# A change to a kernel

A Trainium2 kernel in raw Bass. Each change is traced through the code before it is run; then its result is given, and at the end why.

## The kernel

This version passes the check below. Parts that the changes do not touch are left out, as marked.

~~~python
from contextlib import ExitStack
import numpy as np
import concourse.bass as bass
from concourse import mybir
ALU = mybir.AluOpType
ACT = mybir.ActivationFunctionType
AX = mybir.AxisListType
RMAX = bass.bass_isa.ReduceOp.max
F32 = mybir.dt.float32
F16 = mybir.dt.float16
I32 = mybir.dt.int32
U32 = mybir.dt.uint32
U8 = mybir.dt.uint8
P = 128
N = 12500
D = 256
NE = 200000
NX = 8
F = 1024
CAP = -(-5 * N // (4 * NX))
DK = D // P
# ... lines 22 to 24 left out
QT = 4
QN = QT * P
NQ = -(-N // QN)
NB = NQ * QT
ET = -(-NE // P)
EFULL = NE // P
ETAIL = NE - EFULL * P
GT = 8
RG = 4
NG = -(-ET // (GT * RG)) * RG
EP = NG * GT
PAD_DST = NB * P - QN + 255
SLOTS = QN * -(-CAP // QN)
SG = SLOTS // QN
ROW = D + 12
R5 = 5
X_SCALE, W_SCALE, MID_SCALE = 2.0 ** 10, 2.0 ** 8, 2.0 ** 4
# ... lines 42 to 44 left out
assert NQ % R5 == 0 and NG % RG == 0 and D == 2 * P and PAD_DST >= N
def walk(engine, stages, count, ring):
# ... lines 47 to 52 left out
    with engine.Fori(1, count // ring - 1) as it:
        for j in range(ring):
            for stage, lag in stages:
                stage(it * ring + j - lag, (j - lag) % ring, it if j >= lag else it - 1)
    for s in range(count - ring, count + max(lag for _, lag in stages)):
        step(s)
def wait_count(engine, sem, value, register, step=1):
    if isinstance(value, int):
        engine.wait_ge(sem, value)
    else:
        engine.wait_ge(sem, register)
        engine.reg_add(register, register, step)
def counter(engine, name, start):
    register = engine.alloc_register(name)
    engine.reg_mov(register, start)
    return register
def at(q, n=1):
    return bass.ds(q * n, n)
def kernel_program(nc, x, src, dst, src_tail, dst_tail, eps, W1, b1, W2, b2, gamma, beta, gate_w, gate_b,
                   w1, xb1, w2, xb2, out):
    table = nc.dram_tensor("table", (NB * P, 2 * D), F16, kind="Internal").ap()
    buf = nc.dram_tensor("slot_rows", (NX * SLOTS, ROW), F32, kind="Internal").ap()
    with ExitStack() as whole:
        def keep(name, shape, dt):
            return whole.enter_context(nc.sbuf_tensor(name, shape, dt))
# ... lines 78 to 80 left out
        with ExitStack() as gnn:
            def hold(name, shape, dt):
                return gnn.enter_context(nc.sbuf_tensor(name, shape, dt))
            nodes = hold("nodes", [P, NQ, QT * D], F32)
            src_all = hold("src_all", [P, EP], I32)
            dst_all = hold("dst_all", [P, EP], F32)
            ctl = hold("ctl", [P, NG], I32)
            base = hold("base", [P, NB], F32)
            iota = hold("iota", [P, P], F16)
            stats = hold("stats", [P, DK, NQ * 6], F32)
            W1s = hold("W1s", [P, DK, H1], F32)
            W2s = hold("W2s", [P, H1C, D], F32)
            b1s = hold("b1s", [P, H1C], F32)
            b2s = hold("b2s", [P, DK], F32)
            gam = hold("gam", [P, DK], F32)
            bet = hold("bet", [P, DK], F32)
            stage_norm(nc, x, src, dst, src_tail, dst_tail, eps, W1, b1, W2, b2, gamma, beta, table,
                       ident, onesf, epsc, nodes, src_all, dst_all, ctl, base, iota, W1s, W2s, b1s, b2s, gam, bet)
            stage_edges(nc, table, buf, ident, nodes, src_all, dst_all, ctl, base, iota, stats, W1s, W2s, b1s, b2s)
            stage_route(nc, x, gate_w, gate_b, buf, out, ident, onesf, epsc, nodes, stats, gam, bet)
        stage_experts(nc, buf, w1, xb1, w2, xb2, out, ident)
def stage_norm(nc, x, src, dst, src_tail, dst_tail, eps, W1, b1, W2, b2, gamma, beta, table,
               ident, onesf, epsc, nodes, src_all, dst_all, ctl, base, iota, W1s, W2s, b1s, b2s, gam, bet):
    with ExitStack() as ctx:
        def sb(name, shape, dt):
            return ctx.enter_context(nc.sbuf_tensor(name, shape, dt))
        def sem(name):
            return ctx.enter_context(nc.semaphore(name))
        xin = sb("n_xin", [P, R5, QT, D], F32)
        pair = sb("n_pair", [P, R5, QT, 2 * D], F16)
# ... lines 111 to 119 left out
        ext = sb("n_ext", [P, 2, NG], F32)
        low_of = sb("n_low_of", [P, NG], F32)
        allx = sb("n_allx", [P, 2, NG], F32)
        blki = sb("n_blki", [P, 2, NG], I32)
        blks = sb("n_blks", [P, 2, NG], I32)
        sfx = sb("n_sfx", [P, 2, NG + 128], F32)
        sfi = sb("n_sfi", [P, NG], I32)
        sfs = sb("n_sfs", [P, NG], I32)
        packed = sb("n_packed", [P, 2, NG], F32)
        s_x = [sem(f"n_x{j}") for j in range(R5)]
        s_tab = [sem(f"n_tab{j}") for j in range(R5)]
        s_pad, s_src, s_dst, s_w, s_eps = sem("n_pad"), sem("n_src"), sem("n_dst"), sem("n_w"), sem("n_eps_in")
        s_self, s_epsc, s_const, s_id = sem("n_self"), sem("n_epsc"), sem("n_const"), sem("n_id")
        s_stat, s_var, s_std, s_rst, s_xn = sem("n_stat"), sem("n_var"), sem("n_std"), sem("n_rst"), sem("n_xn")
        s_hi, s_term, s_lo = sem("n_hi"), sem("n_term"), sem("n_lo")
        s_ext, s_all, s_rng = sem("n_ext_s"), sem("n_all"), sem("n_rng")
        with nc.Block() as block:
            @block.sync
            def _(sp):
                def load(q, j, rnd):
# ... lines 140 to 142 left out
                    if isinstance(q, int) and q == NQ - 1:
                        sp.dma_start(xin[:, j, 0, :], x[q * QN:q * QN + P, :]).then_inc(s_x[j], 16)
                        sp.dma_start(xin[0:N - q * QN - P, j, 1, :], x[q * QN + P:N, :]).then_inc(s_x[j], 16)
                    else:
                        sp.dma_start(xin[:, j, :, :],
                                     x[at(q, QN), :].rearrange("(t p) d -> p t d", p=P)).then_inc(s_x[j], 16)
                def store(q, j, rnd):
                    sp.wait_ge(s_lo, q + 1)
                    sp.dma_start(table[at(q, QN), :].rearrange("(t p) d -> p t d", p=P),
# ... lines 152 to 160 left out
                sp.dma_start(src_all[:, 0:EFULL], src).then_inc(s_src, 16)
                sp.dma_start(src_all[0:ETAIL, EFULL:EFULL + 1], src_tail).then_inc(s_src, 16)
                with sp.Fori(1, NQ // R5 - 1) as it:
                    for j in range(R5):
                        store(it * R5 + j - R5, j, it - 1)
                        load(it * R5 + j, j, it)
# ... lines 167 to 175 left out
            def _(pool):
                nc.gpsimd.memset(src_all[:, EFULL:EP], 0).then_inc(s_pad, 1)
                nc.gpsimd.memset(dsti[:, EFULL:EP], PAD_DST).then_inc(s_pad, 1)
                nc.gpsimd.memset(epsl[:, :], EPS / X_SCALE**2).then_inc(s_epsc, 1)
# ... lines 180 to 189 left out
                def term(q, j, rnd):
                    wait_count(pool, s_xn, q + 1, normed)
                    nc.gpsimd.tensor_tensor(nodes[:, at(q), :].rearrange("p a b -> p (a b)"),
# ... lines 193 to 200 left out
                normed = counter(pool, "n_normed", R5 + 1)
# ... lines 202 to 206 left out
            def _(act):
                act.dma_start(W1s[:, :, :], W1.rearrange("(k p) f -> p k f", p=P)).then_inc(s_w, 16)
                act.dma_start(W2s[:, :, :], W2.rearrange("(k p) f -> p k f", p=P)).then_inc(s_w, 16)
# ... lines 210 to 212 left out
                def std(q, j, rnd):
                    act.wait_ge(s_var, q + 1)
                    nc.scalar.activation(sd[:, j, :], mv[:, j, :, 1], ACT.Sqrt, scale=1.0 / X_SCALE**2,
# ... lines 216 to 230 left out
            def _(dve):
                dve.wait_ge(s_eps, 16)
                nc.vector.tensor_scalar(selfs[:, :], epsb[:, :], 1.0, 1.0 / X_SCALE, ALU.add,
                                        ALU.mult).then_inc(s_self, 1)
                stat_seen = counter(dve, "n_stat_seen", R5 + 1)
# ... lines 236 to 252 left out
                                                   in1=rsl[:, j, :], op0=ALU.mult, op1=ALU.mult).then_inc(s_rst, 1)
                def low(q, j, rnd):
                    dve.wait_ge(s_hi, q + 1)
                    nc.vector.tensor_tensor(pair[:, j, :, D:2 * D], xin[:, j, :, :], pair[:, j, :, 0:D],
                                            ALU.subtract).then_inc(s_lo, 1)
                def ranges(q, j, rnd):
                    if not isinstance(q, int):
                        return
                    if q == 3:
                        dve.wait_ge(s_dst, 32)
                        nc.vector.tensor_copy(dst_all[:, :], dsti[:, :]).then_inc(s_rng, 1)
                        dve.wait_ge(s_rng, 1)
                        by_group = dst_all[:, :].rearrange("p (g t) -> p g t", t=GT)
                        nc.vector.tensor_reduce(low_of[:, :], by_group, AX.X, ALU.min).then_inc(s_ext, 1)
                        nc.vector.tensor_reduce(ext[:, 1, :], by_group, AX.X, ALU.max).then_inc(s_ext, 1)
                        dve.wait_ge(s_ext, 2)
                        nc.vector.tensor_scalar(ext[:, 0, :], low_of[:, :], -1.0, None, ALU.mult).then_inc(s_ext, 1)
                    if q == NQ - R5:
                        link = [1]
                        def then(ins):
                            link[0] += 1
                            ins.then_inc(s_rng, 1)
                            dve.wait_ge(s_rng, link[0])
                        dve.wait_ge(s_all, 1)
                        nc.vector.tensor_scalar(blki[:, 0, :], allx[:, 0, :], -1.0, None, ALU.mult).then_inc(s_rng, 1)
                        nc.vector.tensor_copy(blki[:, 1, :], allx[:, 1, :]).then_inc(s_rng, 1)
                        link[0] += 2
                        dve.wait_ge(s_rng, link[0])
                        then(nc.vector.tensor_scalar(blks[:, :, :], blki[:, :, :], 7, None, ALU.arith_shift_right))
                        then(nc.vector.memset(sfx[:, :, :], float(NB)))
                        then(nc.vector.tensor_copy(sfx[:, 0, 0:NG - 1], blks[:, 0, 1:NG]))
                        for k in range(8):
                            then(nc.vector.tensor_tensor(sfx[:, (k + 1) % 2, 0:NG], sfx[:, k % 2, 0:NG],
                                                         sfx[:, k % 2, 1 << k:(1 << k) + NG], ALU.min))
                        then(nc.vector.tensor_copy(sfi[:, :], sfx[:, 0, 0:NG]))
                        then(nc.vector.tensor_scalar(sfs[:, :], sfi[:, :], 2, None, ALU.arith_shift_right))
                        then(nc.vector.tensor_scalar(packed[:, 0, :], blks[:, 1, :], 128.0, 128.0, ALU.mult, ALU.add))
                        then(nc.vector.scalar_tensor_tensor(out=packed[:, 1, :], in0=sfs[:, :], scalar=16384.0,
                                                            in1=packed[:, 0, :], op0=ALU.mult, op1=ALU.add))
                        nc.vector.tensor_tensor(ctl[:, :], packed[:, 1, :], blks[:, 0, :], ALU.add)
                walk(dve, [(stat, 0), (norm, 1), (low, 2), (ranges, 0)], NQ, R5)
def stage_edges(nc, table, buf, ident, nodes, src_all, dst_all, ctl, base, iota, stats, W1s, W2s, b1s, b2s):
    with ExitStack() as ctx:
        def sb(name, shape, dt):
            return ctx.enter_context(nc.sbuf_tensor(name, shape, dt))
        def psum(name, shape, dt):
# ... lines 299 to 318 stand in the diff
            sem("e_hrow_s"), sem("e_turn"), sem("e_hT_s"), sem("e_up_s"), sem("e_mid_s"), sem("e_down_s"),
            sem("e_h2"))
        blocks_of = nodes[:, :, :].rearrange("p q (t d) -> p (q t) d", d=D)
# ... lines 322 to 347 stand in the diff
                                bass.IndirectOffsetOnAxis(ap=idx[:, r, t:t + 1], axis=0)).then_inc(s_got[r], 16)
            @block.tensor
            def _(pe):
                turn = pe.alloc_register("turn")
                done = pe.alloc_register("done")
                pe.reg_mov(turn, 1)
                made = pe.alloc_register("made")
                pe.reg_mov(done, 0)
                pe.reg_mov(made, 0)
                pe.sem_inc(s_free, RG)
                pe.sem_inc(s_turn, 1)
                def transposes(q):
                    pe.wait_ge(s_hrow, q + 1)
                    for k in range(DK):
                        for t in range(QT):
                            ins = nc.tensor.transpose(turned[:, k, t * P:(t + 1) * P],
                                                      hrow[:, t, k * P:(k + 1) * P], ident[:, :])
                    ins.then_inc(s_turn, 1)
                def products(q):
                    pe.wait_ge(s_hT, q + 1)
                    for c in range(H1C):
                        if c >= 2:
                            pe.wait_ge(s_mid, q * H1C + c - 1)
                        for k in range(DK):
                            ins = nc.tensor.matmul(up[:, c % 2, :], W1s[:, k, c * P:(c + 1) * P], hT[:, k, :],
                                                   start=(k == 0), stop=(k == DK - 1))
                        ins.then_inc(s_up, 1)
# ... lines 375 to 381 stand in the diff
                    return nc.s_assert_within(number, 0, NQ - 1,
                                              skip_runtime_bounds_check_because="stage_norm packs it")
                with pe.Fori(0, NG // RG) as it:
                    for r in range(RG):
                        word = pe.value_load(ctl[0:1, at(it * RG + r)], min_val=0, max_val=1 << 20)
                        first = pe.snap(word % 128)
                        end = pe.snap((word // 128) % 128)
# ... lines 389 to 406 stand in the diff
                                with pe.If(number > 0):
                                    products(quad(pe.snap(made)))
                                    pe.reg_add(made, made, 1)
                                transposes(quad(number))
                        pe.reg_mov(done, whole)
                products(NQ - 1)
            @block.scalar
            def _(act):
                def mlp(q):
                    act.wait_ge(s_turn, q + 2)
                    nc.scalar.activation(hT[:, :, :], turned[:, :, :], ACT.Identity).then_inc(s_hT, 1)
                    for c in range(H1C):
                        act.wait_ge(s_up, q * H1C + c + 1)
                        nc.scalar.activation(mid[:, c, :], up[:, c % 2, :], ACT.Relu,
                                             bias=b1s[:, c:c + 1]).then_inc(s_mid, 1)
# ... lines 422 to 428 stand in the diff
            @block.vector
            def _(dve):
# ... lines 431 to 449 stand in the diff
                    for c in range(DK):
                        nc.vector.bn_stats(stats[:, c, at(q, 6)], nodes[:, at(q), c * QN:c * QN + width].rearrange(
                            "p a b -> p (a b)"))
                def quad(number):
                    return nc.s_assert_within(number, 0, NQ - 1,
                                              skip_runtime_bounds_check_because="stage_norm packs it")
                def block_no(register):
                    return at(nc.s_assert_within(dve.snap(register), 0, NB - 1,
                                                 skip_runtime_bounds_check_because="stage_norm packs it"))
                with dve.Fori(0, NG // RG) as it:
                    for r in range(RG):
                        word = dve.value_load(ctl[0:1, at(it * RG + r)], min_val=0, max_val=1 << 20)
                        first = dve.snap(word % 128)
# ... lines 463 to 489 stand in the diff
                                nc.vector.tensor_scalar(hrow[:, :, :].rearrange("p t d -> p (t d)"),
                                                        nodes[:, at(q), :].rearrange("p a b -> p (a b)"),
                                                        1.0, None, ALU.mult).then_inc(s_hrow, 1)
                                with dve.If(number > 1):
                                    batch_stats(quad(dve.snap(measured)))
                                    dve.reg_add(measured, measured, 1)
                            dve.wait_ge(s_flush, flushed)
                            dve.reg_add(flushed, flushed, 1)
                        dve.reg_mov(done, whole)
                batch_stats(NQ - 2)
                batch_stats(NQ - 1, N - (NQ - 1) * QN)
def stage_route(nc, x, gate_w, gate_b, buf, out, ident, onesf, epsc, nodes, stats, gam, bet):
    with ExitStack() as ctx:
        def sb(name, shape, dt):
            return ctx.enter_context(nc.sbuf_tensor(name, shape, dt))
        def psum(name, shape, dt):
            return ctx.enter_context(nc.psum_tensor(name, shape, dt))
        def sem(name):
            return ctx.enter_context(nc.semaphore(name))
        bnv = sb("r_bnv", [P, DK, 2], F32)
        bns = sb("r_bns", [P, DK], F32)
        bnr = sb("r_bnr", [P, DK], F32)
        scale = sb("r_scale", [P, DK], F32)
        ms = sb("r_ms", [P, DK], F32)
        shift = sb("r_shift", [P, DK], F32)
        gw = sb("r_gw", [P, DK, NX], F32)
        gb = sb("r_gb", [P, NX], F32)
        tri = sb("r_tri", [P, P], F32)
        rev = sb("r_rev", [P, NX], F32)
        node1 = sb("r_node1", [P, NB], F32)
        xin = sb("r_xin", [P, R5, QT, D], F32)
        row = sb("r_row", [P, R5, QT, ROW], F32)
        hbn = sb("r_hbn", [P, DK, QN], F32)
        xn = sb("r_xn", [P, QT, D], F32)
        xT = sb("r_xT", [P, DK, QN], F32)
        st = sb("r_st", [P, R5, QT, 6], F32)
        mv = sb("r_mv", [P, R5, QT, 2], F32)
        sd = sb("r_sd", [P, R5, QT], F32)
        lg = sb("r_lg", [P, QT, NX], F32)
        mx = sb("r_mx", [P, QT], F32)
        cand = sb("r_cand", [P, QT, NX], F32)
        best = sb("r_best", [P, QT], F32)
        hot = sb("r_hot", [P, QT, NX], F32)
        seen = sb("r_seen", [P, QT + 1, NX], F32)
        mine = sb("r_mine", [P, QT, NX], F32)
        pos = sb("r_pos", [P, QT], F32)
# ... lines 536 to 540 left out
        turned = psum("r_turned", [P, QT, D], F32)
        back = psum("r_back", [P, DK, QN], F32)
        logit = psum("r_logit", [P, QT, NX], F32)
        count = psum("r_count", [P, QT, NX], F32)
        s_gw, s_const, s_tri, s_rows, s_bn = sem("r_gw_s"), sem("r_const"), sem("r_tri_s"), sem("r_rows"), sem("r_bn")
        s_bnsd = sem("r_bnsd")
        s_x = [sem(f"r_x{j}") for j in range(R5)]
        s_out = [sem(f"r_out{j}") for j in range(R5)]
        s_scat = [sem(f"r_scat{j}") for j in range(R5)]
        s_hbn, s_turn, s_x2, s_var, s_std, s_rstd, s_xn, s_back, s_xT, s_logit = (
            sem("r_hbn_s"), sem("r_turn"), sem("r_x2_s"), sem("r_var"), sem("r_std"), sem("r_rstd"), sem("r_xn_s"),
            sem("r_back_s"), sem("r_xT_s"), sem("r_logit_s"))
        s_stat, s_hotv, s_hot, s_count, s_slotv, s_slot, s_node = (
            sem("r_stat"), sem("r_hotv"), sem("r_hot_s"), sem("r_count_s"), sem("r_slotv"), sem("r_slot_s"),
            sem("r_node_s"))
        with nc.Block() as block:
            @block.sync
            def _(sp):
                sp.dma_start(gw[:, :, :], gate_w.rearrange("(k p) e -> p k e", p=P)).then_inc(s_gw, 16)
                sp.dma_start(gb[:, :], gate_b.unsqueeze(0).broadcast_to((P, NX))).then_inc(s_gw, 16)
                def load(q, j, rnd):
                    if not (isinstance(rnd, int) and rnd == 0):
                        sp.wait_ge(s_x2, q - R5 + 1)
                    if isinstance(q, int) and q == NQ - 1:
                        sp.dma_start(xin[:, j, 0, :], x[q * QN:q * QN + P, :]).then_inc(s_x[j], 16)
                        sp.dma_start(xin[0:N - q * QN - P, j, 1, :], x[q * QN + P:N, :]).then_inc(s_x[j], 16)
                    else:
                        sp.dma_start(xin[:, j, :, :],
                                     x[at(q, QN), :].rearrange("(t p) d -> p t d", p=P)).then_inc(s_x[j], 16)
                def store(q, j, rnd):
                    sp.wait_ge(s_x2, q + 1)
                    if isinstance(q, int) and q == NQ - 1:
                        sp.dma_start(out[q * QN:q * QN + P, :], row[:, j, 0, 0:D]).then_inc(s_out[j], 16)
                        sp.dma_start(out[q * QN + P:N, :], row[0:N - q * QN - P, j, 1, 0:D]).then_inc(s_out[j], 16)
                    else:
                        sp.dma_start(out[at(q, QN), :].rearrange("(t p) d -> p t d", p=P),
                                     row[:, j, :, 0:D]).then_inc(s_out[j], 16)
# ... lines 578 to 581 left out
            def _(pool):
                ready = counter(pool, "r_ready", R5 + 1)
                nc.gpsimd.memset(row[:, :, :, D + 3:D + 4], 0.0).then_inc(s_rows, 1)
                nc.gpsimd.memset(seen[:, :, :], 0.0).then_inc(s_const, 1)
                nc.gpsimd.iota(rev[:, :], pattern=[[-1, NX]], base=NX, channel_multiplier=0,
# ... lines 587 to 591 left out
                bound = pool.to_reg(NX * SLOTS - 1)
                def scatter(q, j, rnd):
                    wait_count(pool, s_slot, q + 1, ready)
                    for t in range(QT):
                        pool.indirect_dma_start(
                            buf, bass.IndirectOffsetOnAxis(ap=slots[:, j, t:t + 1], axis=0), row[:, j, t, :], None,
# ... lines 598 to 603 left out
            def _(pe):
                def turn(q, j, rnd):
# ... lines 606 to 608 left out
                    for t in range(QT):
                        for k in range(DK):
# ... lines 611 to 613 left out
                def turn_back(q, j, rnd):
# ... lines 615 to 617 left out
                    for k in range(DK):
                        for t in range(QT):
                            ins = nc.tensor.transpose(back[:, k, t * P:(t + 1) * P],
                                                      xn[:, t, k * P:(k + 1) * P], ident[:, :])
                    ins.then_inc(s_back, 1)
                def gate(q, j, rnd):
# ... lines 624 to 626 left out
                    for t in range(QT):
                        for k in range(DK):
                            ins = nc.tensor.matmul(logit[:, t, :], xT[:, k, t * P:(t + 1) * P], gw[:, k, :],
                                                   start=(k == 0), stop=(k == DK - 1))
                    ins.then_inc(s_logit, 1)
                def counts(q, j, rnd):
# ... lines 633 to 635 left out
                    nc.tensor.matmul(count[:, :, :], tri[:, :], hot[:, :, :], start=True, stop=False)
# ... lines 637 to 640 left out
                walk(pe, [(counts, 4), (turn, 1), (gate, 3), (turn_back, 2)], NQ, R5)
            @block.scalar
            def _(act):
# ... lines 644 to 646 left out
                def norm(q, j, rnd):
                    if not (isinstance(q, int) and q == 0):
                        act.wait_ge(s_turn, q)
                    for k in range(DK):
                        ins = nc.scalar.activation(
                            hbn[:, k, :], nodes[:, at(q), k * QN:(k + 1) * QN].rearrange("p a b -> p (a b)"),
                            ACT.Identity, bias=shift[:, k:k + 1], scale=scale[:, k:k + 1])
                    ins.then_inc(s_hbn, 1)
                def rows(q, j, rnd):
# ... lines 656 to 658 left out
                    for t in range(QT):
                        ins = nc.scalar.activation(xn[:, t, :], row[:, j, t, 0:D], ACT.Identity,
                                                   bias=row[:, j, t, D + 1:D + 2], scale=row[:, j, t, D:D + 1])
# ... lines 662 to 665 left out
                def columns(q, j, rnd):
# ... lines 667 to 669 left out
                    nc.scalar.activation(xT[:, :, :], back[:, :, :], ACT.Identity).then_inc(s_xT, 1)
                walk(act, [(columns, 3), (rows, 2), (norm, 0), (std, 1)], NQ, R5)
            @block.vector
            def _(dve):
                for k in range(DK):
# ... lines 675 to 687 left out
                stat_seen = counter(dve, "r_stat_seen", R5)
                def add(q, j, rnd):
# ... lines 690 to 697 left out
                    nc.vector.tensor_tensor(row[:, j, :, 0:D], turned[:, :, :], xin[:, j, :, :],
                                            ALU.add).then_inc(s_x2, 1)
                    dve.wait_ge(s_x2, q + 1)
                    for t in range(QT):
                        ins = nc.vector.bn_stats(st[:, j, t, :], row[:, j, t, 0:D])
# ... lines 703 to 707 left out
                def norm(q, j, rnd):
                    dve.wait_ge(s_std, q + 1)
                    nc.vector.reciprocal(row[:, j, :, D], sd[:, j, :]).then_inc(s_rstd, 1)
                    dve.wait_ge(s_rstd, q * 2 + 1)
                    nc.vector.scalar_tensor_tensor(out=row[:, j, :, D + 1], in0=mv[:, j, :, 0], scalar=-1.0,
                                                   in1=row[:, j, :, D], op0=ALU.mult, op1=ALU.mult
                                                   ).then_inc(s_rstd, 1)
                def pick(q, j, rnd):
                    CH = 10
                    def then(k, ins):
                        ins.then_inc(s_hotv, 1)
                        dve.wait_ge(s_hotv, q * CH + k)
# ... lines 720 to 722 left out
                    then(1, nc.vector.tensor_tensor(lg[:, :, :], logit[:, :, :],
                                                    gb[:, :].unsqueeze(1).broadcast_to((P, QT, NX)), ALU.add))
                    then(2, nc.vector.tensor_reduce(mx[:, :], lg[:, :, :], AX.X, ALU.max))
                    then(3, nc.vector.tensor_tensor(row[:, j, :, D + 4:ROW], lg[:, :, :],
                                                    mx[:, :].unsqueeze(2).broadcast_to((P, QT, NX)), ALU.subtract))
                    then(4, nc.vector.scalar_tensor_tensor(
                        out=cand[:, :, :], in0=row[:, j, :, D + 4:ROW], scalar=0.0,
                        in1=rev[:, :].unsqueeze(1).broadcast_to((P, QT, NX)), op0=ALU.is_ge, op1=ALU.mult))
                    then(5, nc.vector.tensor_reduce(best[:, :], cand[:, :, :], AX.X, ALU.max))
                    nc.vector.tensor_tensor(hot[:, :, :], rev[:, :].unsqueeze(1).broadcast_to((P, QT, NX)),
                                            best[:, :].unsqueeze(2).broadcast_to((P, QT, NX)),
                                            ALU.is_equal).then_inc(s_hotv, 1)
                    then(7, nc.vector.tensor_copy(seen[:, 0, :], seen[:, QT, :]))
                    for t in range(QT - 1):
                        then(8 + t, nc.vector.tensor_tensor(seen[:, t + 1, :], seen[:, t, :], hot[:, t, :], ALU.add))
                    nc.vector.tensor_tensor(seen[:, QT, :], seen[:, QT - 1, :], hot[:, QT - 1, :],
                                            ALU.add).then_inc(s_hot, 1)
                def place(q, j, rnd):
                    CH = 7
                    def then(k, ins):
                        ins.then_inc(s_slotv, 1)
                        dve.wait_ge(s_slotv, q * CH + k)
                    dve.wait_ge(s_count, q + 1)
                    dve.wait_ge(s_hot, q + 1)
                    then(1, nc.vector.tensor_tensor(mine[:, :, :], count[:, :, :], hot[:, :, :], ALU.mult))
                    then(2, nc.vector.tensor_reduce(pos[:, :], mine[:, :, :], AX.X, ALU.add))
                    then(3, nc.vector.scalar_tensor_tensor(out=slot[:, :], in0=best[:, :], scalar=-float(SLOTS),
# ... lines 750 to 752 left out
                    then(5, nc.vector.tensor_scalar(pad[:, :], node1[:, at(q, QT)], float(N), SKIP, ALU.is_gt,
                                                    ALU.mult))
                    nc.vector.tensor_scalar(row[:, j, :, D + 2], node1[:, at(q, QT)], 1.0, None,
                                            ALU.mult).then_inc(s_slotv, 1)
                    then(7, nc.vector.scalar_tensor_tensor(out=slot2[:, :], in0=slot[:, :],
                                                           scalar=float(NX * SLOTS - 1), in1=over[:, :],
                                                           op0=ALU.add, op1=ALU.add))
                    nc.vector.tensor_tensor(slots[:, j, :], slot2[:, :], pad[:, :], ALU.add).then_inc(s_slot, 1)
                walk(dve, [(place, 4), (add, 1), (pick, 3), (norm, 1)], NQ, R5)
def stage_experts(nc, buf, w1, xb1, w2, xb2, out, ident):
    with ExitStack() as ctx:
        def sb(name, shape, dt):
            return ctx.enter_context(nc.sbuf_tensor(name, shape, dt))
        def psum(name, shape, dt):
            return ctx.enter_context(nc.psum_tensor(name, shape, dt))
        def sem(name):
            return ctx.enter_context(nc.semaphore(name))
        NS = NX * SG
        R8 = 2 * SG
        RR = 4
        MB = 4
        w1f = sb("x_w1f", [P, DK, F], F32)
        w2f = sb("x_w2f", [P, FC, D], F32)
        b1f = sb("x_b1f", [P, FC], F32)
        w1h = sb("x_w1h", [P, 2, DK, F], F16)
        w1l = sb("x_w1l", [P, 2, DK, F], F16)
        w2h = sb("x_w2h", [P, 2, FC, D], F16)
        w2l = sb("x_w2l", [P, 2, FC, D], F16)
        b1s = sb("x_b1s", [P, 2, FC], F32)
        b2s = sb("x_b2s", [P, 2, D], F32)
        row = sb("x_row", [P, RR, QT, ROW], F32)
        xn = sb("x_xn", [P, QT, D], F32)
        xTh = sb("x_xTh", [P, 2, DK, QN], F16)
        xTl = sb("x_xTl", [P, 2, DK, QN], F16)
        midf = sb("x_midf", [P, MB, QN], F32)
        midh = sb("x_midh", [P, 2, FC, QN], F16)
        midl = sb("x_midl", [P, 2, FC, QN], F16)
        ex = sb("x_ex", [P, QT, NX], F32)
# ... lines 791 to 800 left out
        first_row = sb("x_first_row", [1, NX, SG], F32)
        taken = sb("x_taken", [1, NX, SG], F32)
        groups = sb("x_groups", [1, NX // 2, 2], F32)
        words = sb("x_words", [1, NX // 2], I32)
        turned = psum("x_turned", [P, DK, QN], F32)
        up = psum("x_up", [P, MB, QN], F32)
        down = psum("x_down", [P, QT, D], F32)
        s_row = [sem(f"x_row{j}") for j in range(RR)]
        s_scat = [sem(f"x_scat{j}") for j in range(RR)]
        s_zero, s_first, s_groups, s_w, s_whi, s_split = (
            sem("x_zero"), sem("x_first"), sem("x_groups_s"), sem("x_w"), sem("x_whi"), sem("x_split"))
        s_xn, s_turn, s_xT, s_xlo, s_up, s_mid, s_mlo, s_down, s_exp, s_meta, s_yv, s_res = (
            sem("x_xn_s"), sem("x_turn"), sem("x_xT_s"), sem("x_xlo"), sem("x_up_s"), sem("x_mid_s"), sem("x_mlo"),
            sem("x_down_s"), sem("x_exp"), sem("x_meta"), sem("x_yv"), sem("x_res_s"))
# ... lines 815 to 818 left out
        def group_counts(engine):
            word = engine.alloc_register("round_word")
            engine.wait_ge(s_groups, 3)
            def take(s, j, rnd):
                if j == 0:
                    engine.reg_mov(word, engine.value_load(words[0:1, at(rnd)], min_val=0, max_val=63))
            def branch(own, j, work, skip):
                if j == 0:
                    engine.reg_mov(own, word)
                used = engine.snap(engine.snap(own) % 8) if j < SG else engine.snap(engine.snap(own) // 8)
# ... lines 829 to 833 left out
        with nc.Block() as block:
            @block.sync
            def _(sp):
                def weights(s, j, rnd):
                    e = expert(j, rnd)
                    if j % SG or (isinstance(s, int) and e + 1 >= NX):
# ... lines 840 to 845 left out
                def fetch(e, h):
                    sp.dma_start(w1f[:, :, :], w1[at(e), :, :].rearrange("a (k p) f -> p (a k) f", p=P)).then_inc(s_w, 16)
                    sp.dma_start(w2f[:, :, :], w2[at(e), :, :].rearrange("a (k p) d -> p (a k) d", p=P)).then_inc(s_w, 16)
                    with nc.allow_non_contiguous_dma(reason="small vector"):
                        sp.dma_start(b1f[:, :], xb1[at(e), :].rearrange("a (c p) -> p (a c)", p=P)).then_inc(s_w, 16)
                    sp.dma_start(b2s[:, h, :], xb2[at(e), :].broadcast_to((P, D))).then_inc(s_w, 16)
                def load(s, j, rnd):
                    if not (isinstance(s, int) and s < RR):
                        sp.wait_ge(s_res, s - RR + 1)
                    sp.dma_start(row[:, j % RR, :, :],
                                 buf[at(s, QN), :].rearrange("(t p) d -> p t d", p=P)).then_inc(s_row[j % RR], 16)
                with nc.allow_non_contiguous_dma(reason="one word of the first slot of each group"):
                    sp.dma_start(first_row[:, :, :], buf.rearrange("(e g n) d -> n e g d", g=SG, n=QN)[0:1, :, :, D + 2]
# ... lines 859 to 862 left out
            def _(pool):
                take, branch = group_counts(pool)
                lows = pool.alloc_register("lows_word")
                ready = counter(pool, "x_ready", R8 + 1 - 3)
# ... lines 867 to 887 left out
                nc.gpsimd.memset(res[:, :, :, :], 0.0).then_inc(s_zero, 1)
# ... lines 889 to 892 left out
            def _(pe):
                take, branch = group_counts(pe)
                ups = pe.alloc_register("ups_word")
                downs = pe.alloc_register("downs_word")
                def turn(s, j, rnd):
# ... lines 898 to 900 left out
                    for k in range(DK):
# ... lines 902 to 905 left out
                def product_up(s, j, rnd):
                    h = j // SG
                    def work():
                        pe.wait_ge(s_split, expert(j, rnd) + 1)
                        pe.wait_ge(s_xlo, s + 1)
                        for c in range(FC):
# ... lines 912 to 914 left out
                            passes = [(w, x, k) for k in range(DK) for w, x in ((w1h, xTh), (w1h, xTl), (w1l, xTh))]
                            for n, (w, x, k) in enumerate(passes):
                                ins = nc.tensor.matmul(up[:, c % MB, :], w[:, h, k, cols], x[:, j % 2, k, :],
# ... lines 918 to 924 left out
                def product_down(s, j, rnd):
                    h = j // SG
                    def work():
# ... lines 928 to 930 left out
                        for t in range(QT):
# ... lines 932 to 934 left out
                            for n, (m, w, k) in enumerate(passes):
                                ins = nc.tensor.matmul(down[:, t, :], m[:, j % 2, k, rows], w[:, h, k, :],
# ... lines 937 to 943 left out
                walk(pe, [(take, 0), (turn, 0), (product_up, 1), (product_down, 2)], NS, R8)
            @block.scalar
            def _(act):
                take, branch = group_counts(act)
                mids = act.alloc_register("mids_word")
                def columns(s, j, rnd):
# ... lines 950 to 952 left out
                    nc.scalar.activation(xTh[:, j % 2, :, :], turned[:, :, :], ACT.Identity,
                                         scale=X_SCALE).then_inc(s_xT, 1)
                def expo(s, j, rnd):
# ... lines 956 to 958 left out
                    nc.scalar.activation(ex[:, :, :], row[:, j % RR, :, D + 4:ROW], ACT.Exp).then_inc(s_exp, 1)
                def hidden(s, j, rnd):
                    h = j // SG
                    def work():
# ... lines 963 to 965 left out
                        for c in range(FC):
# ... lines 967 to 969 left out
                            for m in (midf[:, c % MB, :], midh[:, j % 2, c, :]):
                                ins = nc.scalar.activation(m, up[:, c % MB, :], ACT.Relu, bias=b1s[:, h, c:c + 1],
                                                           scale=MID_SCALE / (X_SCALE * W_SCALE))
# ... lines 973 to 993 left out
            def _(dve):
# ... lines 995 to 1042 left out
                def finish(s, j, rnd):
                    r = j % RR
                    def then(k, ins):
                        ins.then_inc(s_yv, 1)
                        dve.wait_ge(s_yv, s * 7 + k)
# ... lines 1048 to 1073 left out
                dve.wait_ge(s_zero, 1)
# ... lines 1075 to 1091 left out
    ins, aps = {}, {}
# ... lines 1093 to 1099 left out
~~~

## The check

Each version is built for the chip and then run in the instruction-level simulator with its race detector on. The run must end, and the outputs must be finite and agree with the reference within bounds. A version can fail by a data race, a semaphore race, a deadlock, NaN or inf, wrong values, a read of memory that it has not written, or a refusal by the build. The simulator fills memory that was never written with NaN and refuses most reads of bytes that still belong to an earlier tile.

## Change 1, to the kernel above

~~~diff
--- before.py
+++ after.py
@@ -299,20 +299,22 @@
             return ctx.enter_context(nc.psum_tensor(name, shape, dt))
         def sem(name):
             return ctx.enter_context(nc.semaphore(name))
+        HR = 4
+        LAG = 2
         ZR = 8
         got = sb("e_got", [P, RG, GT, 2 * D], F16)
         idx = sb("e_idx", [P, RG, GT], I32)
-        hot = sb("e_hot", [P, 2, GT, P], F16)
+        hot = sb("e_hot", [P, HR, GT, P], F16)
         hrow = sb("e_hrow", [P, QT, D], F32)
         hT = sb("e_hT", [P, DK, QN], F32)
         mid = sb("e_mid", [P, H1C, QN], F32)
         zero = sb("e_zero", [P, ZR * ROW], F32)
-        sums = psum("e_sums", [P, 2, 2 * D], F32)
+        sums = psum("e_sums", [P, HR, 2 * D], F32)
         turned = psum("e_turned", [P, DK, QN], F32)
         up = psum("e_up", [P, 2, QN], F32)
-        down = psum("e_down", [P, DK, QN], F32)
         s_flush = sem("e_flush")
-        s_free, s_idx, s_zero, s_zeroed = sem("e_free"), sem("e_idx_s"), sem("e_zero_s"), sem("e_zeroed")
+        s_free, s_zero, s_zeroed = sem("e_free"), sem("e_zero_s"), sem("e_zeroed")
+        s_idx = [sem(f"e_idx{h}") for h in range(2)]
         s_got = [sem(f"e_got{r}") for r in range(RG)]
         s_hot, s_sum, s_add = sem("e_hot_s"), sem("e_sum"), sem("e_add")
         s_hrow, s_turn, s_hT, s_up, s_mid, s_down, s_h2 = (
@@ -322,26 +324,37 @@
         with nc.Block() as block:
             @block.sync
             def _(sp):
+                ZERO = NX * SLOTS // (P * ZR)
+                def indices(n, h):
+                    sp.dma_start(idx[:, 2 * h:2 * h + 2, :],
+                                 src_all[:, at(n * 2 + h, 2 * GT)]).then_inc(s_idx[h], 16)
+                def next_indices(it):
+                    for h in range(2):
+                        for r in range(2 * h, 2 * h + 2):
+                            sp.wait_ge(s_got[r], it * (16 * GT) + 16 * GT)
+                        indices(it + 1, h)
+                for h in range(2):
+                    indices(0, h)
                 sp.wait_ge(s_zero, 1)
-                with sp.Fori(0, NX * SLOTS // (P * ZR)) as c:
-                    sp.wait_ge(s_got[0], c * (16 * GT) + 16 * GT)
-                    sp.dma_start(buf[at(c, P * ZR), :].rearrange("(p r) d -> p (r d)", p=P),
+                with sp.Fori(0, ZERO) as it:
+                    next_indices(it)
+                    sp.dma_start(buf[at(it, P * ZR), :].rearrange("(p r) d -> p (r d)", p=P),
                                  zero[:, :]).then_inc(s_zeroed, 16)
-                sp.wait_ge(s_zeroed, 16 * (NX * SLOTS // (P * ZR)))
+                with sp.Fori(ZERO, NG // RG - 1) as it:
+                    next_indices(it)
+                sp.wait_ge(s_zeroed, 16 * ZERO)
             @block.gpsimd
             def _(pool):
-                free = pool.alloc_register("free")
-                have = pool.alloc_register("have")
-                pool.reg_mov(free, 1)
-                pool.reg_mov(have, 1)
+                free = counter(pool, "free", 1)
+                have = [counter(pool, f"have{h}", 16) for h in range(2)]
                 nc.gpsimd.memset(zero[:, :], 0.0).then_inc(s_zero, 1)
-                with pool.Fori(0, NG // RG) as it:
+                with pool.Fori(0, NG // RG):
                     for r in range(RG):
+                        if r % 2 == 0:
+                            pool.wait_ge(s_idx[r // 2], have[r // 2])
+                            pool.reg_add(have[r // 2], have[r // 2], 16)
                         pool.wait_ge(s_free, free)
                         pool.reg_add(free, free, 1)
-                        nc.gpsimd.tensor_copy(idx[:, r, :], src_all[:, at(it * RG + r, GT)]).then_inc(s_idx, 1)
-                        pool.wait_ge(s_idx, have)
-                        pool.reg_add(have, have, 1)
                         for t in range(GT):
                             pool.indirect_dma_start(
                                 got[:, r, t, :], None, table,
@@ -375,7 +388,7 @@
                     pe.wait_ge(s_mid, q * H1C + H1C)
                     for c in range(DK):
                         for k in range(H1C):
-                            ins = nc.tensor.matmul(down[:, c, :], W2s[:, k, c * P:(c + 1) * P], mid[:, k, :],
+                            ins = nc.tensor.matmul(up[:, c, :], W2s[:, k, c * P:(c + 1) * P], mid[:, k, :],
                                                    start=(k == 0), stop=(k == H1C - 1))
                     ins.then_inc(s_down, 1)
                 def quad(number):
@@ -389,18 +402,18 @@
                         whole = pe.snap(word // 16384)
                         pe.wait_ge(s_got[r], it * (16 * GT) + 16 * GT)
                         with pe.Fori(first, end):
-                            half = pe.snap(turn) % 2
+                            place = pe.snap(turn) % HR
                             pe.wait_ge(s_hot, turn)
                             pe.wait_ge(s_add, turn)
                             pe.reg_add(turn, turn, 1)
                             for t in range(GT):
                                 for part in range(2):
-                                    ins = nc.tensor.matmul(sums[:, half, 0:D], hot[:, half, t, :],
+                                    ins = nc.tensor.matmul(sums[:, place, 0:D], hot[:, place, t, :],
                                                            got[:, r, t, part * D:(part + 1) * D],
                                                            start=(t == 0 and part == 0),
                                                            stop=(t == GT - 1 and part == 1))
                             ins.then_inc(s_sum, 1)
-                        pe.wait_ge(s_sum, turn)
+                        pe.wait_ge(s_sum, pe.snap(pe.snap(turn) + 1))
                         pe.sem_inc(s_free, 1)
                         with pe.If(pe.snap(done) < whole):
                             with pe.Fori(done, whole) as number:
@@ -422,7 +435,7 @@
                     act.wait_ge(s_down, q + 1)
                     for c in range(DK):
                         nc.scalar.activation(
-                            nodes[:, at(q), c * QN:(c + 1) * QN].rearrange("p a b -> p (a b)"), down[:, c, :],
+                            nodes[:, at(q), c * QN:(c + 1) * QN].rearrange("p a b -> p (a b)"), up[:, c, :],
                             ACT.Identity, bias=b2s[:, c:c + 1]).then_inc(s_h2, 1)
                 with act.Fori(0, NQ) as q:
                     mlp(q)
@@ -431,19 +444,24 @@
                 turn = dve.alloc_register("turn")
                 done = dve.alloc_register("done")
                 last = dve.alloc_register("last")
+                older = dve.alloc_register("older")
                 flushed = dve.alloc_register("flushed")
                 dve.reg_mov(turn, 1)
                 dve.reg_mov(done, 0)
                 measured = dve.alloc_register("measured")
                 dve.reg_mov(last, 0)
+                dve.reg_mov(older, 0)
                 dve.reg_mov(measured, 0)
                 dve.reg_mov(flushed, 1)
-                nc.vector.memset(sums[:, :, 0:D], 0.0).then_inc(s_sum, 1)
-                dve.wait_ge(s_sum, 1)
+                nc.vector.memset(sums[:, :, 0:D], 0.0).then_inc(s_sum, LAG)
+                dve.wait_ge(s_sum, LAG)
                 dve.sem_inc(s_add, 1)
-                def add_sums(half, b):
+                def place_of(back):
+                    return dve.snap(dve.snap(turn) + (HR - back)) % HR
+                def add_sums(back, b):
+                    place = dve.snap(place_of(back))
                     row = blocks_of[:, b, :].rearrange("p a d -> p (a d)")
-                    return nc.vector.scalar_tensor_tensor(out=row, in0=sums[:, half, 0:D], scalar=1.0 / X_SCALE,
+                    return nc.vector.scalar_tensor_tensor(out=row, in0=sums[:, place, 0:D], scalar=1.0 / X_SCALE,
                                                           in1=row, op0=ALU.mult, op1=ALU.add)
                 def batch_stats(q, width=QN):
                     dve.wait_ge(s_h2, q * DK + DK)
@@ -463,27 +481,33 @@
                         end = dve.snap((word // 128) % 128)
                         whole = dve.snap(word // 16384)
                         with dve.Fori(first, end) as number:
-                            half, other = dve.snap(dve.snap(turn) % 2), dve.snap((dve.snap(turn) + 1) % 2)
-                            b, before = block_no(number), block_no(last)
+                            place = dve.snap(place_of(0))
+                            b, before = block_no(number), block_no(older)
                             nc.vector.scalar_tensor_tensor(
-                                out=hot[:, half, :, :],
+                                out=hot[:, place, :, :],
                                 in0=dst_all[:, at(it * RG + r, GT)].unsqueeze(2).broadcast_to((P, GT, P)),
                                 scalar=base[:, b], in1=iota[:, :].unsqueeze(1).broadcast_to((P, GT, P)),
                                 op0=ALU.subtract, op1=ALU.is_equal).then_inc(s_hot, 1)
                             dve.wait_ge(s_sum, turn)
                             dve.wait_ge(s_add, turn)
-                            add_sums(other, before).then_inc(s_add, 1)
+                            add_sums(LAG, before).then_inc(s_add, 1)
+                            dve.reg_mov(older, last)
                             dve.reg_mov(last, number)
                             dve.reg_add(turn, turn, 1)
                         with dve.If(dve.snap(done) < whole):
-                            half = dve.snap((dve.snap(turn) + 1) % 2)
-                            before = block_no(last)
-                            dve.wait_ge(s_sum, turn)
+                            before, newest = block_no(older), block_no(last)
+                            dve.wait_ge(s_sum, dve.snap(dve.snap(turn) + 1))
                             dve.wait_ge(s_add, turn)
-                            add_sums(half, before).then_inc(s_flush, 1)
-                            dve.wait_ge(s_flush, flushed)
-                            dve.reg_add(flushed, flushed, 1)
+                            def then(ins):
+                                ins.then_inc(s_flush, 1)
+                                dve.wait_ge(s_flush, flushed)
+                                dve.reg_add(flushed, flushed, 1)
+                            then(add_sums(2, before))
+                            then(add_sums(1, newest))
                             nc.vector.memset(sums[:, :, 0:D], 0.0).then_inc(s_flush, 1)
+                            open_block = dve.snap(whole * QT)
+                            dve.reg_mov(last, open_block)
+                            dve.reg_mov(older, open_block)
                             with dve.Fori(done, whole) as number:
                                 q = quad(number)
                                 dve.wait_ge(s_turn, q + 1)
~~~

### Trace

1. Hunks in order.
 - Allocations: `hot` and `sums` go from 2 to `HR`=4 places, `down` is removed, and `s_idx` becomes two semaphores.
 - Sync: loads `idx` by DMA in halves, in the zeroing loop and in a second loop added after it.
 - Pool: the copy is removed; it waits on `s_idx[r // 2]`.
 - PE: the down product goes into `up[:, c, :]`; `place = turn % HR`; the release wait is `turn + 1`.
 - ACT: reads `up` for the result.
 - DVE: `s_sum` is seeded with 2, `older` is added, the add lags by two, the flush makes two adds, and `last` and `older` are reset.

2. Space. PSUM: `sums` is 4 × 512 fp32 = 4 banks, `turned` 2 and `up` 2, so 8 of 8 with `down` gone. A leftover reader of `down` would be an undefined name; both uses are in the diff and both are changed. In SBUF `hot` grows by 4 KiB. The width H1 is set in lines left out; with H1=512 the stage holds about 187 KiB, well under about 208.

3. Index columns. N=12500 and NE=200000 give ET=1563, NG=196, EP=1568 and 49 trips. `at(n * 2 + h, 2 * GT)` covers 16 columns. Trip 0, h=0 is columns 0..15, groups 0 and 1. Trip 24, h=1 is 49·16=784..799, groups 98 and 99. Trip 48, h=1 is 97·16=1552..1567, ending exactly at EP. ZERO = 16384/1024 = 16. The loops run `it` 0..15 and 16..47, loading n=1..48; n=0 is preloaded. Every half is loaded once.

4. Can the load overwrite indices still being read? It waits for `s_got[r]` at `it * 128 + 128` for both r of its half. Each gather adds 16, eight per trip, so 128 means all gathers of that slot have landed. By the Trainium skill's DMA page a full count means the data has landed, so the indices have been used. Two DMAs sharing `s_idx[h]` could mix partial counts, but load it+1 waits on gathers that themselves waited for load it; one is in flight at a time. Pool's `have` is 16, 32, ..., 784. For odd r no wait is needed, since r=1 shares half 0 and r=3 shares half 1.

5. Who writes `src_all` before the first SP read? Stage_norm's DMAs and pool memset do, in an earlier Block. The wait on `s_src` is in lines left out; Pool's reader was in this same later Block, so only the reader's engine moves. The destination is `[P, 2, GT]` and the source `[P, 16]`: equal element counts, different shapes. Elsewhere the DMA operands are rearranged to equal shapes. Whether the builder accepts this is not shown, so a small build risk remains. The partition is dim 0 on both sides, which is legal.

6. SP and Pool progress. Pool trip 0 needs only the preload and `s_free`, seeded 4. SP's `it`=0 waits on trip-0 gathers. Trip 1 of Pool needs SP's loads and PE's release of group 0, and neither waits on a later item. The `s_zero` memset precedes Pool's loop. No cycle appears.

7. Counting `s_sum`. The memset gives 2 and matmul T makes it T+2. DVE at turn T waits `s_sum >= T`, so product T−2 is complete, and `place_of(2)` = (T+2)%4 is the place of T−2. T=1: reads place 3, zero, into block 0. T=2: place 0, zero, into block 0. T=3: place 1, product 1; `older` then holds the number of turn 1, because turn 2 moved `last` there. The middle trip T=50 reads place 0, product 48. Each product is added once, to its own block.

8. Overwriting `sums`. PE at T writes place T%4 after `s_add >= T`, meaning 1 plus T−1 adds. The previous user T−4 was added at turn T−2, which is included. For the initially zero places, place 3 is read at DVE turn 1 and written at PE turn 3, which needs `s_add` 3. Does DVE share a bank with PE? The add at T reads bank T−2; PE can be at T−1 or T but not T+1, since `s_add` is only T. Banks differ, so no collision.

9. Overwriting `hot`. DVE writes place T after turn T−1's wait `s_sum >= T-1`, which proves matmul T−3 done and hence T−4. That closes the reuse. The first two PE turns are held by `s_hot` and by `s_add`, which is seeded after `wait_ge(s_sum, LAG)`; no PE increment can meet the seed wait.

10. PE release: after the inner loop `turn` is T+1 and the wait is T+2, exactly product T complete. `s_free` then releases `got` safely. It waits on PE's own completed work, so it cannot hang.

11. Flush. `turn`=T+1; the wait of T+2 is product T. `place_of(2)` is T−1 with `older`; `place_of(1)` is T with `last`. If both name one block, `then` waits between them. `flushed` from 1: waits 1 and 2, the memset makes 3, and the closing wait is 3. All counts agree. The memset follows both adds' completions, and PE cannot start T+1 until DVE raises `s_hot` after the closing wait. With one product since the prior flush, the T−1 place is zero and `older` is the open block, which is harmless.

12. Reset index. `whole * QT` is the first block of the unfinished quad, so later zero adds stay away from rows ACT rewrites. At the last group `sfx` holds NB=100, whole=25, giving block 100, out of range for NB−1=99. Is it used? It is stored in the last group only. Pads have block (12800−257)//128=97, so earlier suffix minima stay at quad 24 or lower. No `block_no` follows the last flush. That is closed.

13. Reuse of `up`. The down product waits `s_mid` at `q * H1C + H1C`, so every Relu has read `up`. Does products(q+1), with no `s_mid` wait for c<2, overwrite `up` before ACT's final reads? It first waits `s_hT >= q + 2`. The ACT instruction raising that is issued after both h2 activations of q; the Trainium skill states ScalarE is strict FIFO, and an engine-attached increment fires on completion. In this code `s_hbn` likewise rests on the last of several activations. ACT reads after `s_down`, while PE's only possible next work is `turned`, in other banks, or edge sums. q=0 and q=12 behave alike; after q=24 PE has no further work in this Block.

14. New operands. The strided fp32 memset and the `scalar_tensor_tensor` with one PSUM tensor input are legal. `then_inc(s_sum, LAG)` adds 2 on a compute instruction, where the skill's overview lists increments of 1; a builder objection is possible but not shown. Register use grows by a few values on DVE.

15. Weighing. No ordering or value fault was found. Remaining doubts are the unequal DMA shapes, the increment of 2 and registers, all build matters. The riskiest access is PE's rewrite of `up` over ACT's unread result, closed by `pe.wait_ge(s_hT, q + 1)` in the next call together with ACT's order. The forecast is a pass.

Verdict before the run: it passes the check (chance of passing: 83 in 100).

### Result

The version passed the check.

## Why change 1 passed

A near version failed with a data race:

~~~text
PsumBankConflict: PSUM bank conflict (core 0): PE WRITE(e_sums) and the earlier DVE READ(e_sums) both use PSUM bank 0, partitions 0-31, and nothing orders them: the earlier instruction is DVE instruction #303 and engine PE is only synchronized with DVE instructions through #300.
[cut]
~~~

From that version to this one (the hunks that bear on the fault; 2 others are left out):

~~~diff
--- before.py
+++ after.py
@@ -310,8 +310,7 @@
         mid = sb("e_mid", [P, H1C, QN], F32)
         zero = sb("e_zero", [P, ZR * ROW], F32)
-        sums = psum("e_sums", [P, HR, D], F32)
+        sums = psum("e_sums", [P, HR, 2 * D], F32)
         turned = psum("e_turned", [P, DK, QN], F32)
         up = psum("e_up", [P, 2, QN], F32)
-        down = psum("e_down", [P, DK, QN], F32)
         s_flush = sem("e_flush")
         s_free, s_zero, s_zeroed = sem("e_free"), sem("e_zero_s"), sem("e_zeroed")
@@ -390,5 +389,5 @@
                     for c in range(DK):
                         for k in range(H1C):
-                            ins = nc.tensor.matmul(down[:, c, :], W2s[:, k, c * P:(c + 1) * P], mid[:, k, :],
+                            ins = nc.tensor.matmul(up[:, c, :], W2s[:, k, c * P:(c + 1) * P], mid[:, k, :],
                                                    start=(k == 0), stop=(k == H1C - 1))
                     ins.then_inc(s_down, 1)
@@ -410,5 +409,5 @@
                             for t in range(GT):
                                 for part in range(2):
-                                    ins = nc.tensor.matmul(sums[:, place, :], hot[:, place, t, :],
+                                    ins = nc.tensor.matmul(sums[:, place, 0:D], hot[:, place, t, :],
                                                            got[:, r, t, part * D:(part + 1) * D],
                                                            start=(t == 0 and part == 0),
@@ -437,5 +436,5 @@
                     for c in range(DK):
                         nc.scalar.activation(
-                            nodes[:, at(q), c * QN:(c + 1) * QN].rearrange("p a b -> p (a b)"), down[:, c, :],
+                            nodes[:, at(q), c * QN:(c + 1) * QN].rearrange("p a b -> p (a b)"), up[:, c, :],
                             ACT.Identity, bias=b2s[:, c:c + 1]).then_inc(s_h2, 1)
                 with act.Fori(0, NQ) as q:
@@ -463,5 +462,5 @@
                     place = dve.snap(place_of(back))
                     row = blocks_of[:, b, :].rearrange("p a d -> p (a d)")
-                    return nc.vector.scalar_tensor_tensor(out=row, in0=sums[:, place, :], scalar=1.0 / X_SCALE,
+                    return nc.vector.scalar_tensor_tensor(out=row, in0=sums[:, place, 0:D], scalar=1.0 / X_SCALE,
                                                           in1=row, op0=ALU.mult, op1=ALU.add)
                 def batch_stats(q, width=QN):
~~~

The riskiest point is the widened overlap. At turn T DVE reads the product of turn T−2, while PE, held by `pe.wait_ge(s_hot, turn)` and `pe.wait_ge(s_add, turn)`, may still be writing turn T−1 or T. `sums = psum("e_sums", [P, HR, 2 * D], F32)` makes each place 512 fp32, one 2 KiB bank, so places T−2, T−1 and T lie in three banks. Only `0:D` of each is used; the rest is padding that separates banks.

The near version had `[P, HR, D]`: 1 KiB a place, places 0 and 1 in one bank and 2 and 3 in the next. DVE turn 2 reads place 0 and PE turn 1 writes place 1, with nothing between them. The message names that kind of pair, a PE write and a DVE read of `e_sums` in bank 0; which turn it was is likely an even one, not printed. The PSUM page gives the rule: two engines collide per bank and quadrant, even at different addresses.

Four banks for `sums`, two for `turned` and two for `up` fill all eight, so `down` had to go. Its product now lands in `up`. `pe.wait_ge(s_mid, q * H1C + H1C)` protects the Relu reads. The next `pe.wait_ge(s_hT, q + 1)` protects ACT's last reads, because ACT issues the `hT` copy after them in a strict FIFO.

On a chip. No chip run of this version is shown, and a pass in the simulator leaves that open.

The trace in hindsight. The forecast was right. Step 8 decided it: it asked whether DVE shares a bank with PE, allowed PE at T−1 or T, and found the banks distinct, resting on step 2's four banks for `sums`. Step 13 closed the reuse of `up` that pays for those banks. Step 2's 187 KiB rested on a guessed H1. Step 5 rested on left-out lines for the `s_src` wait. The result settles the open build doubts: the `[P, 2, GT]` against 16-column DMA shapes, the increment of `LAG` on the memset, and the register count were all accepted.

To carry over. When a change lets one engine write a PSUM place while another reads a neighbouring place, compute the bank of every pair that can overlap; separate columns within one bank do not suffice. Then check the waits of any buffer reused to free the extra banks.
